# A change to a kernel

A Trainium2 kernel in raw Bass. Each change is traced through the code before it is run; then its result is given, and at the end why.

## The inputs

From the reference program:

~~~python
kernel_name = 'mk_sandwich_d1_jaxref_r8_6a6fe5'
~~~

The reference program's inputs, by name, type and shape:

~~~text
L0_attn_x: float32 [4, 512, 128]
L0_attn_w_qkv: float32 [384, 128]
L0_attn_w_out: float32 [128, 128]
L0_ffn_router_w: float32 [128, 8]
L0_ffn_w1: float32 [8, 128, 128]
L0_ffn_w2: float32 [8, 128, 128]
L0_ffn_shared_gate_up: float32 [128, 256]
L0_ffn_shared_down: float32 [128, 128]
L0_ffn_shared_gate_w: float32 [128, 1]
~~~

## The kernel

This version passes the check below. Parts that the changes do not touch are left out, as marked.

~~~python
import math
from contextlib import ExitStack
import concourse.bass as bass
from concourse import mybir
F32 = mybir.dt.float32
F32R = mybir.dt.float32r
U32 = mybir.dt.uint32
ACT = mybir.ActivationFunctionType
ALU = mybir.AluOpType
AX = mybir.AxisListType
P = 128
B, T, D = 4, 512, 128
NT = T // P
HT = NT // 2
H, HD = 16, 8
G = 4
HG = H // G
KEYS = 64
KB = NT * KEYS
SNAKE = 23
E = 8
RC = E + 2
VW = 32
QSCALE = float(HD) ** -0.5
EPS = 1e-5
ADDED = 4
TANH = 4
MROW = 96
C_ID, C_SEL = 0, P
C_HM = C_SEL + G * 8 * 32
C_ONE = C_HM + HG
C_VM = C_ONE + G * HG
C_VB = C_VM + 2
C_IO = C_VB + VW
C_END = C_IO + E
def snake_parts():
    rows = T // SNAKE
    return rows - rows % 2, rows * SNAKE
def hidden_bank(n):
    if n == E + 4:
        return 1
    return 4 + n % 2 if n < E + 2 else (2, 4, 3)[(n - E - 2) % 3]
def output_bank(m, tile=0):
    if m == (E + 1) * B - 1 and tile >= HT:
        return 0
    return (3, 0)[m % 2] if m < E + 1 else 5 + (m - E - 1) % 3
def scalar_k(b, k):
    return k in ((-1, 1, 3) if b == B - 1 else (-1, 1, 3, 5))
def weighted(m, tiles=NT):
    b, k = m // (E + 1), m % (E + 1) - 1
    mine = [(c, j) for c in range(B) for j in range(-1, E) if scalar_k(c, j) == scalar_k(b, k)]
    return "yb" if scalar_k(b, k) else "ya", NT * mine.index((b, k)) + tiles
def made(b, k):
    if b == 0:
        return ("sh0", k + 2) if k < TANH else ("sh", k - TANH + 1)
    return "sh", E - TANH + (E + 1) * (b - 1) + k + 2
def program(nc, x, w_qkv, w_out, router_w, w1, w2, gate_up, down, gate_w, consts, out):
    rows, tail = snake_parts()
    with ExitStack() as ctx:
        def sb(name, shape, dt=F32):
            return ctx.enter_context(nc.sbuf_tensor(name, shape, dt))
        def sem(name):
            return ctx.enter_context(nc.semaphore(name))
        cst = sb("cst", [P, C_END])
        sel = sb("sel", [P, G, 8, 32], F32R)
        X = sb("X", [P, B, NT, D])
        XN = sb("XN", [P, 2, NT, D])
        xTh = sb("xTh", [P, T], F32R)
        xTl = sb("xTl", [P, T], F32R)
        wqkv_n = sb("wqkv_n", [P, 3, D])
        wqkvh = sb("wqkvh", [P, 3, D], F32R)
        wqkvl = sb("wqkvl", [P, 3, D], F32R)
        wout_n = sb("wout_n", [P, D])
        woT = sb("woT", [P, D])
        qch = sb("qch", [P, T], F32R)
        qcl = sb("qcl", [P, T], F32R)
        kch = sb("kch", [P, KB], F32R)
        kcl = sb("kcl", [P, KB], F32R)
        xkh = sb("xkh", [P, NT, P], F32R)
        xkl = sb("xkl", [P, NT, P], F32R)
        Qs = sb("Qs", [P, 2, G, T], F32R)
        Ks = sb("Ks", [P, G, KB], F32R)
        Kb = sb("Kb", [P, 2, G, NT, HG, KEYS], F32R)
        Vb = sb("Vb", [P, 2, NT, H // 2, VW])
        AVs = sb("AVs", [P, 2, 2 * P])
        kone = sb("kone", [P, G, HG, KEYS], F32R)
        negm = sb("negm", [P, 2, NT, H])
        Mq = sb("Mq", [P, 2, NT, P], F32R)
        Pr = sb("Pr", [P, 4, 4, P])
        rden = sb("rden", [P, 2, 2, H, 2])
        Y = sb("Y", [P, NT, D])
        O = sb("O", [P, 2, NT, D])
        oT = sb("oT", [P, T])
        TR = sb("TR", [P, B, NT, D])
        X3 = sb("X3", [P, NT, D])
        XH = sb("XH", [P, B, T], F32R)
        XL = sb("XL", [P, B, T], F32R)
# ... lines 98 to 100 left out
        w2n = sb("w2n", [P, E, D])
        gun = sb("gun", [P, 2, D])
        guh = sb("guh", [P, 2, D], F32R)
        gul = sb("gul", [P, 2, D], F32R)
        dwn = sb("dwn", [P, D])
        rwn = sb("rwn", [P, RC])
        rwh = sb("rwh", [P, RC], F32R)
        rwl = sb("rwl", [P, RC], F32R)
        hs0 = sb("hs0", [P, 4, T])
        th = XN[:].rearrange("p n t d -> p n (t d)")
        hs = Pr[:].rearrange("p n j q -> p n (j q)")
        acc = X
        Tm = sb("Tm", [P, 3, NT, D])
        FO = XN
        LG = sb("LG", [P, B, NT, RC])
        DL = sb("DL", [P, B, NT, E + 1])
        EX = sb("EX", [P, B, NT, E + 1])
        EZ = sb("EZ", [P, B, NT])
        PB = sb("PB", [P, B, NT, E])
        M8 = sb("M8", [P, B, NT, 8])
        I8 = sb("I8", [P, B, NT, 8], U32)
        EQ = sb("EQ", [P, B, 2, NT, E])
        CW = sb("CW", [P, B, NT, E])
        nmx = sb("nmx", [P, B, 3, NT])
        SG = sb("SG", [P, B, NT])
        mh = sb("mh", [P, B, NT])
        ST = sb("ST", [P, 4, B, NT, 6])
        MV = sb("MV", [P, 4, B, NT, 2])
        VE = sb("VE", [P, 4, B, NT])
        RS = sb("RS", [P, 4, B, NT])
        NM = sb("NM", [P, 4, B, NT])
# ... lines 132 to 134 left out
        ps = [ctx.enter_context(nc.psum_tensor(f"bank{i}", [P, 512], F32)) for i in range(8)]
        S1, S2 = ps[0:2], ps[2:4]
        PA, PBk = ps[4], ps[5]
        PC, PD = ps[6], ps[7]
        names = ("yz ld_cst ld_wqkv ld_wout ld_w1 ld_w2 ld_gu ld_dwn ld_rw "
                 "selr kones vones mzero nhalf_set base_set wT woT_ps wTh wTl woTr "
                 "w1hs w1ls guhs guls rwhs rwls rwz "
                 "xn xT_ps xh xl qc xk qh ql kc kh kl v_ps vb qs_ps qs_a qs_d ks_ps ks kb_d "
                 "s1 mx mq mT_ps mev_a mev_d s2 ex pv avc at rd on oT_ps oTs y tr x3n x3T_ps x3h x3l rt lg "
                 "nx dl ez sm pb m8 i8 eq cw sg "
                 "yc h th_s sh0 sh hp ys ya yb pa fa f1 f2 mh_s step").split()
        S = {n: sem(n) for n in names}
        ld_x = [sem(f"ld_x{b}") for b in range(B)]
        st, ag, ve, pw, nm = ([sem(f"{n}{k}") for k in range(4)] for n in ("st", "ag", "ve", "pw", "nm"))
        stored = [sem(f"stored{b}") for b in range(B)]
        ld_id, kdma = sem("ld_id"), sem("kdma")
        ident = cst[:, C_ID:C_ID + P]
        x_v = x.rearrange("b (t p) d -> b p t d", p=P)
        out_v = out.rearrange("b (t p) d -> b p t d", p=P)
        def bank(t, n, w=P):
            return t[:, 0:n * w].rearrange("p (n w) -> p n w", n=n)
        def y_bank(b):
            return PA if b + 1 < B - 1 else S1[0]
        def x3_bank(b):
            return PA if b + 2 < B - 1 else S1[1]
        def s2_bank(n):
            return n % 2 if n < 8 * (B - 1) else 0
        def snake(src, dst):
            s = src[:, 0:rows * SNAKE].rearrange("p (r two c) -> p r two c", two=2, c=SNAKE)
            d = dst[:, 0:rows * SNAKE].rearrange("p (r two c) -> p r two c", two=2, c=SNAKE)
            return [(s[:, :, 0], d[:, :, 0]), (s[:, :, 1, ::-1], d[:, :, 1]), (src[:, tail:T], dst[:, tail:T])]
        def wait_made(engine, b, k):
            name, value = made(b, k)
            engine.wait_ge(S[name], value)
        def wait_weighted(engine, m):
            name, value = weighted(m)
            engine.wait_ge(S[name], value)
        block = ctx.enter_context(nc.Block())
        @block.sync
        def _(sp):
# ... lines 175 to 178 left out
            for b in range(2, B):
                sp.dma_start(X[:, b], x_v[b]).then_inc(ld_x[b], 16)
            sp.dma_start(rwn[:, 0:E], router_w).then_inc(S["ld_rw"], 16)
            sp.dma_start(rwn[:, E:E + 1], gate_w).then_inc(S["ld_rw"], 16)
            sp.dma_start(gun[:], gate_up.rearrange("d (c f) -> d c f", c=2)).then_inc(S["ld_gu"], 16)
            sp.dma_start(w1n[:], w1.rearrange("e d f -> d e f")).then_inc(S["ld_w1"], 16)
# ... lines 185 to 187 left out
            for u in range(2):
                for s in range(NT):
                    sp.dma_start(Kb[MROW:P, u, :, s].bitcast(F32), kone[MROW:P].bitcast(F32)).then_inc(kdma, 16)
            for b in range(B - 1):
                sp.wait_ge(S["f2"], NT * (b + 1))
# ... lines 193 to 200 left out
        def _(pool):
            nc.gpsimd.memset(nhalf[:], -0.5).then_inc(S["nhalf_set"], 1)
            nc.gpsimd.memset(base[:, :, 0:E], math.e).then_inc(S["base_set"], 1)
            nc.gpsimd.memset(base[:, :, E:E + 1], 1 / math.e).then_inc(S["base_set"], 1)
            nc.gpsimd.memset(rwn[:, E + 1:RC], 0.0).then_inc(S["rwz"], 1)
            nc.gpsimd.memset(Mq[:].bitcast(F32), 0.0).then_inc(S["mzero"], 1)
            def w_low(lo, full, hi, hs_, n, signal):
                pool.wait_ge(hs_, n)
                nc.gpsimd.tensor_tensor(lo, full, hi.bitcast(F32), ALU.subtract).then_inc(signal, 1)
            def key_columns(b):
                if b >= 1:
                    pool.wait_ge(S["v_ps"], b)
                for to, src, done in ((xkh, xTh, "xh"), (xkl, xTl, "xl")):
                    pool.wait_ge(S[done], 3 * (b + 1))
                    nc.gpsimd.tensor_copy(
                        to[:].rearrange("p s (two k) -> p s two k", two=2),
                        src[:, 0:T:2].rearrange("p (s k) -> p s k", s=NT).unsqueeze(2)
                        .to_broadcast([P, NT, 2, KEYS])).then_inc(S["xk"], 1)
            def router_exp(b):
                pool.wait_ge(S["base_set"], 2)
                pool.wait_ge(S["dl"], 2 * (b + 1))
                nc.gpsimd.tensor_tensor(EX[:, b], base[:], DL[:, b], ALU.pow).then_inc(S["ez"], 2)
            def powers(k, b):
                pool.wait_ge(ve[k], b + 1)
                if k == 0 and b == 0:
                    pool.wait_ge(S["nhalf_set"], 1)
                nc.gpsimd.tensor_tensor(RS[:, k, b], VE[:, k, b], nhalf[:], ALU.pow).then_inc(pw[k], 1)
            powers(0, 0)
            powers(0, 1)
            key_columns(0)
            powers(0, 2)
            key_columns(1)
            powers(0, 3)
            w_low(rwl[:], rwn[:], rwh[:], S["rwhs"], 1, S["rwls"])
            w_low(gul[:], gun[:], guh[:], S["guhs"], 1, S["guls"])
            def add_weighted(b):
                for j in (1, 2) if b < B - 1 else (1,):
                    pool.wait_ge(S["yb"], weighted((E + 1) * b + 2 * j + 2)[1])
                    if j == 2:
                        pool.wait_ge(S["pa"], 2 * b + 1)
                    nc.gpsimd.tensor_tensor(Tm[:, 0], Tm[:, 0], Tm[:, j], ALU.add).then_inc(S["pa"], 1)
            for i in range(B):
                if i >= 1:
                    powers(1, i - 1)
                if i + 2 < B:
                    key_columns(i + 2)
                if i >= 1:
                    powers(2, i - 1)
                if i == B - 1:
                    add_weighted(0)
                if i == 0:
                    w_low(w1l[:], w1n[:], w1h[:], S["w1hs"], 1, S["w1ls"])
            router_exp(B - 2)
            for b in range(B - 1):
# ... lines 255 to 261 left out
            for h in range(2):
                pool.wait_ge(ve[3], B + h)
                nc.gpsimd.tensor_tensor(RS[:, 3, B - 1, HT * h:HT * (h + 1)], VE[:, 3, B - 1, HT * h:HT * (h + 1)],
                                        nhalf[:, 0:HT], ALU.pow).then_inc(pw[3], 1)
        @block.tensor
        def _(pe):
            mm, tp = nc.tensor.matmul, nc.tensor.transpose
            def weights_T():
                pe.wait_ge(ld_id, 16)
                pe.wait_ge(S["ld_wqkv"], 16)
                for c in range(3):
                    i = tp(PC[:, c * P:(c + 1) * P], wqkv_n[:, c], ident)
                i.then_inc(S["wT"], 1)
                pe.wait_ge(S["ld_wout"], 16)
                tp(PD[:, 0:P], wout_n[:], ident).then_inc(S["woT_ps"], 1)
            def warm_up(n, width=T):
                for _ in range(n):
                    mm(S1[0][:, 0:width], Y[:, 0], Y[:].rearrange("p t d -> p (t d)")[:, 0:width], start=True, stop=True)
            def x_T(b):
                if b >= 1:
                    pe.wait_ge(S["qs_a"], 3 * b)
                if b >= 3:
                    pe.wait_ge(S["yc"], b - 2)
                for t in range(NT):
                    pe.wait_ge(S["xn"], NT * b + t + 1)
                    i = tp(PA[:, t * P:(t + 1) * P], XN[:, b % 2, t], ident)
                i.then_inc(S["xT_ps"], 1)
            def split3(out_, wh, wl, vh, vl):
                mm(out_, wh, vh, start=True, stop=False)
                mm(out_, wl, vh, start=False, stop=False)
                return mm(out_, wh, vl, start=False, stop=True)
            def qkv(b):
                pe.wait_ge(S["xh"], 3 * (b + 1))
                pe.wait_ge(S["xl"], 3 * (b + 1))
                if b == 0:
                    pe.wait_ge(S["wTh"], 1)
                    pe.wait_ge(S["wTl"], 1)
                else:
                    pe.wait_ge(S["vb"], 2 * b)
                split3(PBk[:], wqkvh[:, 0], wqkvl[:, 0], xTh[:], xTl[:]).then_inc(S["qc"], 1)
                split3(PA[:, 0:KB], wqkvh[:, 1], wqkvl[:, 1], xTh[:, 0:T:2], xTl[:, 0:T:2]).then_inc(S["kc"], 1)
            def select_k(b):
                if b == 0:
                    pe.wait_ge(S["selr"], 1)
                pe.wait_ge(S["kh"], b + 1)
                pe.wait_ge(S["kl"], b + 1)
                for half in range(2):
                    if half == 1:
                        pe.wait_ge(S["qh"], b + 1)
                        pe.wait_ge(S["ql"], b + 1)
                    for g in (0, 1):
                        o = (PA, PBk)[half][0:MROW, g * KB:(g + 1) * KB]
                        mm(o, sel[:, 2 * half + g, 4:7], kch[:], start=True, stop=False)
                        i = mm(o, sel[:, 2 * half + g, 5:8], kcl[:], start=False, stop=True)
                    i.then_inc(S["ks_ps"], 1)
            def select_q(b, g):
                if g < 2:
                    pe.wait_ge(S["ks"], 2 * b + g + 1)
                else:
                    pe.wait_ge(S["qs_a"], 3 * b + g - 1)
                o = (PA, PBk)[g % 2][0:MROW, :]
                mm(o, sel[:, g, 0:3], qch[:], start=True, stop=False)
                mm(o, sel[:, g, 2:5], qcl[:], start=False, stop=True).then_inc(S["qs_ps"], 1)
            def values(b):
                pe.wait_ge(S["qs_d"], b + 1)
                pe.wait_ge(S["xk"], 2 * b + 2)
                for s in range(NT):
                    o = PBk[:, s * P:(s + 1) * P]
                    mm(o, xkh[:, s], wqkvh[:, 2], start=True, stop=False)
                    mm(o, xkh[:, s], wqkvl[:, 2], start=False, stop=False)
                    i = mm(o, xkl[:, s], wqkvh[:, 2], start=False, stop=True)
                i.then_inc(S["v_ps"], 1)
            def scores_q(b, s, halves=(0, 1)):
                for half in halves:
                    n = (b * NT + s) * 2 + half
                    if half == 0:
                        pe.wait_ge(S["qs_a"], 3 * b + 2)
                        pe.wait_ge(S["kb_d"], HG * (b + 1))
                    else:
                        pe.wait_ge(S["qs_a"], 3 * b + 3)
                        pe.wait_ge(S["qs_d"], b + 1)
                    if n >= 2:
                        pe.wait_ge(S["mx"], n - 1)
                    for j in range(2):
                        g = 2 * half + j
                        i = mm(S1[n % 2][:, j * 256:(j + 1) * 256], Qs[0:MROW, b % 2, g, s * P:(s + 1) * P],
                               Kb[0:MROW, b % 2, g, s], start=True, stop=True)
                    i.then_inc(S["s1"], 1)
            def max_T(b):
                pe.wait_ge(S["mq"], 2 * (b + 1))
                if b >= 1:
                    pe.wait_ge(S["avc"], NT * b)
                for s in range(NT):
                    i = tp(PC[:, s * P:(s + 1) * P], Mq[:, b % 2, s].bitcast(F32), ident)
                i.then_inc(S["mT_ps"], 1)
# ... lines 357 to 370 left out
            def attend(b, s):
                if s == 0:
                    pe.wait_ge(S["mev_a"], 2 * b + 2)
                if NT * b + s >= 1:
                    pe.wait_ge(S["avc"], NT * b + s)
                pe.wait_ge(S["vb"], 2 * (b + 1))
                pe.wait_ge(S["vones"], 2)
                for half in range(2):
# ... lines 379 to 384 left out
            def attend_T(b, s):
                pe.wait_ge(S["avc"], NT * b + s + 1)
                if s == 0 and b >= 1:
                    pe.wait_ge(S["oTs"], b)
                if s == 2:
                    pe.wait_ge(S["on"], 2 * b + 1)
                for half in range(2):
                    c = (s % 2) * 2 * P + half * P
                    i = tp(PD[:, c:c + P], AVs[:, s % 2, half * P:(half + 1) * P], ident)
                i.then_inc(S["at"], 1)
            def output_T(b):
                pe.wait_ge(S["on"], 2 * (b + 1))
                for s in range(NT):
                    i = tp(PD[:, s * P:(s + 1) * P], O[:, b % 2, s], ident)
                i.then_inc(S["oT_ps"], 1)
            def project(b):
                pe.wait_ge(S["oTs"], b + 1)
                if b == 0:
                    pe.wait_ge(S["woTr"], 1)
                if b < B - 2:
                    pe.wait_ge(S["qs_a"], 3 * (b + 3))
                elif b < B - 1:
                    pe.wait_ge(S["mx"], 8 * B)
                else:
                    wait_weighted(pe, E - 1)
                for s in range(NT):
                    i = mm(y_bank(b)[:, s * P:(s + 1) * P], oT[:, s * P:(s + 1) * P], woT[:], start=True, stop=True)
                i.then_inc(S["y"], 1)
            def moe_in(b):
                pe.wait_ge(S["x3n"], NT * (b + 1))
                if b < B - 3:
                    pe.wait_ge(S["yc"], b + 2)
                else:
                    pe.wait_ge(S["mx"], 8 * B)
                if b == B - 1:
                    wait_made(pe, 1, 0)
                for s in range(NT):
                    i = tp(x3_bank(b)[:, s * P:(s + 1) * P], X3[:, s], ident)
                i.then_inc(S["x3T_ps"], 1)
            def router(b):
                pe.wait_ge(S["x3h"], b + 1)
                pe.wait_ge(S["x3l"], b + 1)
                pe.wait_ge(S["rwhs"], 1)
                pe.wait_ge(S["rwls"], 1)
                for s in range(NT):
                    xh, xl = XH[:, b, s * P:(s + 1) * P], XL[:, b, s * P:(s + 1) * P]
                    o = x3_bank(b)[:, s * RC:(s + 1) * RC]
                    mm(o, xh, rwh[:], start=True, stop=False)
                    mm(o, xh, rwl[:], start=False, stop=False)
                    i = mm(o, xl, rwh[:], start=False, stop=True)
                i.then_inc(S["rt"], 1)
            pe.wait_ge(S["yz"], 1)
            warm_up(2)
            weights_T()
            warm_up(1, 256)
            x_T(0)
# ... lines 441 to 490 left out
                attend(i, 3)
                attend_T(i, 3)
            def hidden(n, wh, wl, b):
                if b == 0:
                    if n == 0:
                        pe.wait_ge(S["vb"], 2 * B)
                        pe.wait_ge(S["qs_a"], 3 * B)
                        pe.wait_ge(S["yc"], B - 2)
                        pe.wait_ge(S["lg"], B - 3)
                    elif n == 3:
                        pe.wait_ge(S["hp"], 1)
                    elif n >= 2:
                        wait_made(pe, 0, max(n - 4, -1))
                elif n < E + 5:
# ... lines 505 to 508 left out
                    else:
                        pe.wait_ge(S["lg"], B - 1)
                elif n == E + 7:
                    wait_weighted(pe, E)
                else:
# ... lines 514 to 516 left out
                    else:
                        wait_made(pe, c, max(m - 2, -1))
                split3(ps[hidden_bank(n)][:], wh, wl, XH[:, b], XL[:, b]).then_inc(S["h"], 1)
            def outputs(n, lhs, w):
                if n < E + 1:
# ... lines 522 to 539 left out
            def gate(b):
                hidden((E + 2) * b, guh[:, 0], gul[:, 0], b)
            def up(b):
                hidden((E + 2) * b + 1, guh[:, 1], gul[:, 1], b)
            def expert_h(b, e):
                hidden((E + 2) * b + 2 + e, w1h[:, e], w1l[:, e], b)
            def shared_o(b):
                pe.wait_ge(S["hp"], b + 1)
                outputs((E + 1) * b, (hs0 if b == 0 else hs)[:, 3], dwn[:])
            def expert_o(b, e):
                wait_made(pe, b, e)
                outputs((E + 1) * b + 1 + e, (hs0 if b == 0 else hs)[:, e % 3], w2n[:, e])
# ... lines 552 to 618 left out
        def _(act):
            A = nc.scalar.activation
            act.dma_start(X[:, 0], x_v[0]).then_inc(ld_x[0], 16)
            act.dma_start(cst[:, 0:P], consts[:, 0:P]).then_inc(ld_id, 16)
            def normalise_x(b):
                act.wait_ge(nm[0], b + 1)
                act.wait_ge(ld_x[b], 16)
                if b >= 2:
                    act.wait_ge(S["xT_ps"], b - 1)
                for t in range(NT):
                    A(XN[:, b % 2, t], X[:, b, t], ACT.Identity, scale=RS[:, 0, b, t:t + 1],
                      bias=NM[:, 0, b, t:t + 1]).then_inc(S["xn"], 1)
            def x_high(b):
                act.wait_ge(S["xT_ps"], b + 1)
                if b >= 1:
                    act.wait_ge(S["kc"], b)
                    act.wait_ge(S["xk"], 2 * b)
                for s_, d_ in snake(PA, xTh):
                    A(d_, s_, ACT.Copy).then_inc(S["xh"], 1)
            def max_rows(b):
                act.wait_ge(S["mT_ps"], b + 1)
                if b >= 2:
                    act.wait_ge(S["s2"], 8 * (b - 1))
                for g in range(2):
                    A(Qs[MROW:P, b % 2, g], PC[MROW:P, 0:T], ACT.Copy).then_inc(S["mev_a"], 1)
            def qk_high(b):
                act.wait_ge(S["qc"], b + 1)
                if b >= 1:
                    act.wait_ge(S["qs_ps"], G * b)
                A(qch[:], PBk[:], ACT.Copy, scale=QSCALE).then_inc(S["qh"], 1)
                act.wait_ge(S["kc"], b + 1)
                if b >= 1:
                    act.wait_ge(S["ks_ps"], 2 * b)
                A(kch[:], PA[:, 0:KB], ACT.Copy).then_inc(S["kh"], 1)
            def o_copy(b):
                act.wait_ge(S["oT_ps"], b + 1)
                if b >= 1:
                    act.wait_ge(S["y"], b)
                A(oT[:], PD[:], ACT.Copy).then_inc(S["oTs"], 1)
            def y_copy(b):
                act.wait_ge(S["y"], b + 1)
                if b >= 1:
                    act.wait_ge(S["tr"], NT * b)
                A(Y[:], bank(y_bank(b), NT), ACT.Copy).then_inc(S["yc"], 1)
            def q_rows(b, g):
                if b >= 2:
                    act.wait_ge(S["s2"], 8 * (b - 1))
                act.wait_ge(S["qs_ps"], G * b + g + 1)
                A(Qs[0:MROW, b % 2, g], (PA, PBk)[g % 2][0:MROW, :], ACT.Copy).then_inc(S["qs_a"], 1)
            def k_rows(b, half):
                act.wait_ge(S["ks_ps"], 2 * b + half + 1)
                if b >= 1:
                    act.wait_ge(S["kb_d"], HG * b)
                A(Ks[0:MROW, 2 * half:2 * half + 2], (PA, PBk)[half][0:MROW, :].rearrange(
                    "p (g n) -> p g n", g=2), ACT.Copy).then_inc(S["ks"], 1)
            def v_blocks(b):
                act.wait_ge(S["v_ps"], b + 1)
                if b == 0:
                    act.wait_ge(S["vones"], 2)
                if b >= 2:
                    act.wait_ge(S["pv"], NT * (b - 1))
                v = PBk[:].rearrange("p (j two c) -> p j two c", two=2, c=HD)
                o = Vb[:, b % 2].rearrange("p s j c -> p (s j) c")
                for j in range(2):
                    A(o[:, :, j * HD:(j + 1) * HD], v[:, :, j], ACT.Copy,
                      scale=cst[:, C_VM + j:C_VM + j + 1]).then_inc(S["vb"], 1)
            def attended(b, s):
                n = NT * b + s
                act.wait_ge(S["pv"], n + 1)
                if n >= 2:
                    act.wait_ge(S["at"], n - 1)
                A(AVs[:, s % 2], PC[:, (s % 2) * 2 * P:(s % 2 + 1) * 2 * P], ACT.Copy).then_inc(S["avc"], 1)
            def exps(b, s, halves=(0, 1)):
                for half in halves:
                    n = (b * NT + s) * 2 + half
                    act.wait_ge(S["s2"], n + 1)
                    if n >= 4:
                        act.wait_ge(S["pv"], (n - 4) // 2 + 1)
                    A(Pr[:, n % 4], bank(S2[s2_bank(n)], 4), ACT.Exp).then_inc(S["ex"], 1)
            def normalise_3(b, tiles=range(NT)):
                act.wait_ge(nm[2], b + 1)
                if b >= 1:
                    act.wait_ge(S["x3T_ps"], b)
                for t in tiles:
                    A(X3[:, t], TR[:, b, t], ACT.Identity, scale=RS[:, 2, b, t:t + 1],
                      bias=NM[:, 2, b, t:t + 1]).then_inc(S["x3n"], 1)
            def x3_high(b):
                act.wait_ge(S["x3T_ps"], b + 1)
                A(XH[:, b], x3_bank(b)[:], ACT.Copy).then_inc(S["x3h"], 1)
            def router_exp(b):
                act.wait_ge(S["dl"], 2 * (b + 1))
                A(EX[:, b, :, 0:E], DL[:, b, :, 0:E], ACT.Exp).then_inc(S["ez"], 1)
                A(EX[:, b, :, E:E + 1], DL[:, b, :, E:E + 1], ACT.Exp, scale=-1.0).then_inc(S["ez"], 1)
# ... lines 712 to 714 left out
            act.wait_ge(S["wT"], 1)
            A(wqkvh[:], bank(PC, 3), ACT.Copy).then_inc(S["wTh"], 1)
            x_high(0)
            act.wait_ge(S["woT_ps"], 1)
            A(woT[:], PD[:, 0:P], ACT.Copy).then_inc(S["woTr"], 1)
            act.wait_ge(S["ld_cst"], 16)
            A(kone[MROW:P], cst[MROW:P, C_ONE:C_ONE + G * HG].rearrange("p (g h) -> p g h", g=G).unsqueeze(3)
              .to_broadcast([P - MROW, G, HG, KEYS]), ACT.Copy).then_inc(S["kones"], 1)
            qk_high(0)
            k_rows(0, 0)
            k_rows(0, 1)
            for g in range(G - 1):
                q_rows(0, g)
            normalise_x(1)
            v_blocks(0)
            x_high(1)
            act.wait_ge(S["ld_rw"], 32)
            act.wait_ge(S["rwz"], 1)
            A(rwh[:], rwn[:], ACT.Copy).then_inc(S["rwhs"], 1)
            act.wait_ge(S["ld_gu"], 16)
            A(guh[:], gun[:], ACT.Copy).then_inc(S["guhs"], 1)
            qk_high(1)
            k_rows(1, 0)
            k_rows(1, 1)
            act.wait_ge(S["ld_w1"], 16)
            A(w1h[:], w1n[:], ACT.Copy).then_inc(S["w1hs"], 1)
            normalise_x(2)
            for i in range(B - 1):
# ... lines 743 to 775 left out
            def tanh(k):
                n, m = (0, 0) if k < 0 else (k + 2, k + 1)
                act.wait_ge(S["h"], n + 1)
                if m == 0:
                    act.wait_ge(S["s2"], 8 * (B - 1))
                if m >= 2:
                    act.wait_ge(S["sh0"], m - 1)
                A(th[:, m % 2], ps[hidden_bank(n)][:], ACT.Tanh, scale=0.5).then_inc(S["th_s"], 1)
# ... lines 784 to 812 left out
            def finish_out(b, t0=0, t1=NT):
                act.wait_ge(S["mh_s"], 2 * (b + 1) + (2 if t0 else 0))
                if b >= 2:
                    act.wait_ge(stored[b - 2], 16)
                for t in range(t0, t1):
                    act.wait_ge(S["f1"], NT * b + t + 1)
                    A(FO[:, b % 2, t], acc[:, b, t], ACT.Identity, bias=mh[:, b, t:t + 1]).then_inc(S["f2"], 1)
# ... lines 820 to 872 left out
        def _(dve):
            V = nc.vector
            steps = [0]
            def link(ins):
                steps[0] += 1
                ins.then_inc(S["step"], 1)
                dve.wait_ge(S["step"], steps[0])
            def stats(k, b, tiles, t0=0, t1=NT):
                for t in range(t0, t1):
                    V.bn_stats(ST[:, k, b, t], tiles[t]).then_inc(st[k], 1)
                for t in range(t0, t1):
                    dve.wait_ge(st[k], NT * b + t + 1)
                    V.bn_aggr(MV[:, k, b, t], ST[:, k, b, t]).then_inc(ag[k], 1)
                dve.wait_ge(ag[k], NT * b + t1)
                V.tensor_scalar(VE[:, k, b, t0:t1], MV[:, k, b, t0:t1, 1], EPS, None, ALU.add).then_inc(ve[k], 1)
            def neg_mean(k, b):
                dve.wait_ge(pw[k], b + 1)
                V.scalar_tensor_tensor(out=NM[:, k, b], in0=MV[:, k, b, :, 0], scalar=-1.0, in1=RS[:, k, b],
                                       op0=ALU.mult, op1=ALU.mult).then_inc(nm[k], 1)
            def stats_x(b):
                dve.wait_ge(ld_x[b], 16)
                stats(0, b, [X[:, b, t] for t in range(NT)])
            def x_low(b):
                dve.wait_ge(S["xh"], 3 * (b + 1))
                if b >= 1:
                    dve.wait_ge(S["kc"], b)
                    dve.wait_ge(S["xk"], 2 * b)
                for (s_, d_), (_, h_) in zip(snake(PA, xTl), snake(PA, xTh)):
                    V.tensor_tensor(d_, s_, h_.bitcast(F32), ALU.subtract).then_inc(S["xl"], 1)
            def qk_low(b):
                dve.wait_ge(S["qh"], b + 1)
                V.scalar_tensor_tensor(out=qcl[:], in0=PBk[:], scalar=QSCALE, in1=qch[:].bitcast(F32),
                                       op0=ALU.mult, op1=ALU.subtract).then_inc(S["ql"], 1)
                dve.wait_ge(S["kh"], b + 1)
                V.tensor_tensor(kcl[:], PA[:, 0:KB], kch[:].bitcast(F32), ALU.subtract).then_inc(S["kl"], 1)
            def k_blocks(b):
                dve.wait_ge(S["ks"], 2 * b + 2)
                if b >= 2:
                    dve.wait_ge(S["s2"], 8 * (b - 1))
                for h in range(HG):
                    V.tensor_scalar(Kb[0:MROW, b % 2, :, :, h].rearrange("p g s k -> p (g s) k"),
                                    Ks[0:MROW].bitcast(F32).rearrange("p g (s k) -> p (g s) k", k=KEYS),
                                    cst[0:MROW, C_HM + h:C_HM + h + 1], None, ALU.mult).then_inc(S["kb_d"], 1)
            def max_rows(b):
                dve.wait_ge(S["mev_a"], 2 * b + 1)
                if b >= 2:
                    dve.wait_ge(S["s2"], 8 * (b - 1))
                V.tensor_copy(Qs[MROW:P, b % 2, 2:4], Qs[MROW:P, b % 2, 0:1].bitcast(F32)
                              .to_broadcast([P - MROW, 2, T])).then_inc(S["mev_d"], 1)
            def q_rows(b):
                if b >= 2:
                    dve.wait_ge(S["s2"], 8 * (b - 1))
                dve.wait_ge(S["qs_ps"], G * b + G)
                V.tensor_copy(Qs[0:MROW, b % 2, G - 1], PBk[0:MROW, :]).then_inc(S["qs_d"], 1)
            def maxima(b, s):
                for half in range(2):
                    n = (b * NT + s) * 2 + half
                    dve.wait_ge(S["s1"], n + 1)
                    V.tensor_reduce(negm[:, b % 2, s, 8 * half:8 * half + 8], bank(S1[n % 2], 8, KEYS), AX.X,
                                    ALU.max, negate=True).then_inc(S["mx"], 1)
            def max_split(b):
                dve.wait_ge(S["mx"], 8 * (b + 1))
                if b == 0:
                    dve.wait_ge(S["mzero"], 1)
                V.tensor_copy(Mq[:, b % 2, :, MROW:MROW + H], negm[:, b % 2]).then_inc(S["mq"], 1)
                dve.wait_ge(S["mq"], 2 * b + 1)
                V.tensor_tensor(Mq[:, b % 2, :, MROW + H:P], negm[:, b % 2],
                                Mq[:, b % 2, :, MROW:MROW + H].bitcast(F32), ALU.subtract).then_inc(S["mq"], 1)
            def divide(b, c):
                dve.wait_ge(S["at"], NT * b + 2 * c + 2)
                o = PD[:].rearrange("p (j w) -> p j w", w=VW)
                V.reciprocal(rden[:, b % 2, c], o[:, :, 2 * HD:2 * HD + 2]).then_inc(S["rd"], 1)
                dve.wait_ge(S["rd"], 2 * b + c + 1)
                V.tensor_tensor(O[:, b % 2, 2 * c:2 * c + 2].rearrange("p s (j two d) -> p (s j) two d", two=2, d=HD),
                                o[:, :, 0:2 * HD].rearrange("p j (two d) -> p j two d", two=2),
                                rden[:, b % 2, c].unsqueeze(3).to_broadcast([P, H, 2, HD]),
                                ALU.mult).then_inc(S["on"], 1)
            def residual(b):
                dve.wait_ge(S["yc"], b + 1)
                stats(1, b, [Y[:, t] for t in range(NT)])
            def residual2(b):
                neg_mean(1, b)
                for t in range(NT):
                    V.scalar_tensor_tensor(out=TR[:, b, t], in0=Y[:, t], scalar=RS[:, 1, b, t:t + 1],
                                           in1=X[:, b, t], op0=ALU.mult, op1=ALU.add).then_inc(S["tr"], 1)
                dve.wait_ge(S["tr"], NT * (b + 1))
                stats(2, b, [TR[:, b, t] for t in range(NT)])
            def x3_low(b):
                dve.wait_ge(S["x3h"], b + 1)
                V.tensor_tensor(XL[:, b], x3_bank(b)[:], XH[:, b].bitcast(F32), ALU.subtract).then_inc(S["x3l"], 1)
            def route(b):
                dve.wait_ge(S["rt"], b + 1)
                V.tensor_copy(LG[:, b], bank(x3_bank(b), NT, RC)).then_inc(S["lg"], 1)
                dve.wait_ge(S["lg"], b + 1)
                V.tensor_reduce(nmx[:, b, 0], LG[:, b, :, 0:E], AX.X, ALU.max, negate=True).then_inc(S["nx"], 1)
                dve.wait_ge(S["nx"], b + 1)
                V.tensor_tensor(DL[:, b, :, 0:E], LG[:, b, :, 0:E], nmx[:, b, 0].unsqueeze(2).to_broadcast([P, NT, E]),
                                ALU.add).then_inc(S["dl"], 1)
                V.tensor_copy(DL[:, b, :, E:E + 1], LG[:, b, :, E:E + 1]).then_inc(S["dl"], 1)
            def route2(b):
                def wide(a):
                    return a.unsqueeze(2).to_broadcast([P, NT, E])
                dve.wait_ge(S["ez"], 2 * (b + 1))
                V.tensor_scalar(EZ[:, b], EX[:, b, :, E], 1.0, None, ALU.add).then_inc(S["sm"], 1)
                link(V.tensor_reduce(nmx[:, b, 1], EX[:, b, :, 0:E], AX.X, ALU.add))
                dve.wait_ge(S["sm"], b + 1)
# ... lines 979 to 1002 left out
            dve.wait_ge(S["wTh"], 1)
            V.tensor_tensor(wqkvl[:], bank(PC, 3), wqkvh[:].bitcast(F32), ALU.subtract).then_inc(S["wTl"], 1)
            x_low(0)
            neg_mean(0, 1)
# ... lines 1007 to 1009 left out
            for u in range(2):
                V.tensor_copy(Vb[:, u].rearrange("p s j c -> p (s j) c"), cst[:, C_VB:C_VB + VW].unsqueeze(1)
                              .to_broadcast([P, NT * H // 2, VW])).then_inc(S["vones"], 1)
            k_blocks(0)
            stats_x(2)
# ... lines 1015 to 1053 left out
            def accumulate(b, k):
# ... lines 1055 to 1061 left out
                for t in range(NT):
                    name, value = weighted(n - k + before, t + 1)
                    dve.wait_ge(S[name], value)
                    V.scalar_tensor_tensor(out=acc[:, b, t], in0=ps[output_bank(n)][:, t * P:(t + 1) * P],
                                           scalar=CW[:, b, t, k:k + 1], in1=acc[:, b, t],
                                           op0=ALU.mult, op1=ALU.add).then_inc(S["ya"], 1)
            def add_other(b):
                dve.wait_ge(S["pa"], 2 * (b + 1) - (b == B - 1))
                dve.wait_ge(S["ya"], weighted((E + 1) * b + (ADDED if b == B - 1 else E - 1) + 1)[1])
                V.tensor_tensor(acc[:, b], acc[:, b], Tm[:, 0], ALU.add).then_inc(S["fa"], 1)
            def norm_out(b):
                dve.wait_ge(S["ya"], weighted((E + 1) * b + E)[1])
                dve.wait_ge(S["fa"], b + 1)
                stats(3, b, [acc[:, b, t] for t in range(NT)])
            def last_expert():
                b, k, n = B - 1, E - 1, (E + 1) * B - 1
                dve.wait_ge(S["ya"], weighted(n - 1)[1])
                for h in range(2):
                    dve.wait_ge(S["ys"], n + 1 + h)
                    for t in range(HT * h, HT * (h + 1)):
                        V.scalar_tensor_tensor(out=acc[:, b, t], in0=ps[output_bank(n, t)][:, t * P:(t + 1) * P],
                                               scalar=CW[:, b, t, k:k + 1], in1=acc[:, b, t],
                                               op0=ALU.mult, op1=ALU.add).then_inc(S["ya"], 1)
                    dve.wait_ge(S["ya"], weighted(n, HT * (h + 1))[1])
                    stats(3, b, [acc[:, b, t] for t in range(NT)], HT * h, HT * (h + 1))
            def finish(b, t0=0, t1=NT):
                done = 2 * b + (2 if t0 else 0)
                dve.wait_ge(pw[3], b + (2 if t0 else 1))
                V.tensor_tensor(mh[:, b, t0:t1], MV[:, 3, b, t0:t1, 0], RS[:, 3, b, t0:t1],
                                ALU.mult).then_inc(S["mh_s"], 1)
                for t in range(t0, t1):
                    V.scalar_tensor_tensor(out=acc[:, b, t], in0=acc[:, b, t], scalar=RS[:, 3, b, t:t + 1],
                                           in1=TR[:, b, t], op0=ALU.mult, op1=ALU.add).then_inc(S["f1"], 1)
                    if t == t0:
                        dve.wait_ge(S["mh_s"], done + 1)
                        V.tensor_tensor(mh[:, b, t0:t1], NM[:, 1, b, t0:t1], mh[:, b, t0:t1],
                                        ALU.subtract).then_inc(S["mh_s"], 1)
            def silu_0(k):
                n, m = (0, 0) if k < 0 else (k + 2, k + 1)
                dve.wait_ge(S["th_s"], m + 1)
                if k >= 3:
                    dve.wait_ge(S["ys"], k - 1)
                V.scalar_tensor_tensor(out=hs0[:, k % 3 if k >= 0 else 3], in0=th[:, m % 2], scalar=1.0,
                                       in1=ps[hidden_bank(n)][:], op0=ALU.add, op1=ALU.mult).then_inc(S["sh0"], 1)
            def gated(b):
                n = (E + 2) * b + 1
                dve.wait_ge(S["h"], n + 1)
                wait_made(dve, b, -1)
                h_ = (hs0 if b == 0 else hs)[:, 3]
                V.scalar_tensor_tensor(out=h_, in0=h_, scalar=0.5 if b == 0 else 1.0, in1=ps[hidden_bank(n)][:],
                                       op0=ALU.mult, op1=ALU.mult).then_inc(S["hp"], 1)
# ... lines 1113 to 1188 left out
        half = (p // KEYS == j).astype(np.float32)
# ... lines 1190 to 1193 left out
_INS = ["L0_attn_x", "L0_attn_w_qkv", "L0_attn_w_out", "L0_ffn_router_w", "L0_ffn_w1", "L0_ffn_w2",
        "L0_ffn_shared_gate_up", "L0_ffn_shared_down", "L0_ffn_shared_gate_w"]
def kernel(**inputs):
# ... lines 1197 to 1202 left out
    for n, a in named:
        arrays[f"in_{n}"] = a
        args.append(nc.dram_tensor(f"in_{n}", a.shape, mybir.dt.from_np(a.dtype), kind="ExternalInput").ap())
    out = nc.dram_tensor("out", (B, T, D), F32, kind="ExternalOutput").ap()
# ... lines 1207 to 1210 left out
~~~

## The check

Each version is built for the chip and then run in the instruction-level simulator with its race detector on. The run must end, and the outputs must be finite and agree with the reference within bounds. A version can fail by a data race, a semaphore race, a deadlock, NaN or inf, wrong values, a read of memory that it has not written, or a refusal by the build. The simulator fills memory that was never written with NaN and refuses most reads of bytes that still belong to an earlier tile.

## Change 1, to the kernel above

~~~diff
--- before.py
+++ after.py
@@ -76,8 +76,7 @@
         qcl = sb("qcl", [P, T], F32R)
         kch = sb("kch", [P, KB], F32R)
         kcl = sb("kcl", [P, KB], F32R)
-        xkh = sb("xkh", [P, NT, P], F32R)
-        xkl = sb("xkl", [P, NT, P], F32R)
+        vT = sb("vT", [P, NT, 2, KEYS])
         Qs = sb("Qs", [P, 2, G, T], F32R)
         Ks = sb("Ks", [P, G, KB], F32R)
         Kb = sb("Kb", [P, 2, G, NT, HG, KEYS], F32R)
@@ -104,8 +103,7 @@
         gul = sb("gul", [P, 2, D], F32R)
         dwn = sb("dwn", [P, D])
         rwn = sb("rwn", [P, RC])
-        rwh = sb("rwh", [P, RC], F32R)
-        rwl = sb("rwl", [P, RC], F32R)
+        rws = sb("rws", [P, 2, RC], F32R)
         hs0 = sb("hs0", [P, 4, T])
         th = XN[:].rearrange("p n t d -> p n (t d)")
         hs = Pr[:].rearrange("p n j q -> p n (j q)")
@@ -139,7 +137,7 @@
         names = ("yz ld_cst ld_wqkv ld_wout ld_w1 ld_w2 ld_gu ld_dwn ld_rw "
                  "selr kones vones mzero nhalf_set base_set wT woT_ps wTh wTl woTr "
                  "w1hs w1ls guhs guls rwhs rwls rwz "
-                 "xn xT_ps xh xl qc xk qh ql kc kh kl v_ps vb qs_ps qs_a qs_d ks_ps ks kb_d "
+                 "xn xT_ps xh xl qc kv vtd qh ql kh kl v_ps vb qs_ps qs_a qs_d ks_ps ks kb_d "
                  "s1 mx mq mT_ps mev_a mev_d s2 ex pv avc at rd on oT_ps oTs y tr x3n x3T_ps x3h x3l rt lg "
                  "nx dl ez sm pb m8 i8 eq cw sg "
                  "yc h th_s sh0 sh hp ys ya yb pa fa f1 f2 mh_s step").split()
@@ -207,15 +205,6 @@
             def w_low(lo, full, hi, hs_, n, signal):
                 pool.wait_ge(hs_, n)
                 nc.gpsimd.tensor_tensor(lo, full, hi.bitcast(F32), ALU.subtract).then_inc(signal, 1)
-            def key_columns(b):
-                if b >= 1:
-                    pool.wait_ge(S["v_ps"], b)
-                for to, src, done in ((xkh, xTh, "xh"), (xkl, xTl, "xl")):
-                    pool.wait_ge(S[done], 3 * (b + 1))
-                    nc.gpsimd.tensor_copy(
-                        to[:].rearrange("p s (two k) -> p s two k", two=2),
-                        src[:, 0:T:2].rearrange("p (s k) -> p s k", s=NT).unsqueeze(2)
-                        .to_broadcast([P, NT, 2, KEYS])).then_inc(S["xk"], 1)
             def router_exp(b):
                 pool.wait_ge(S["base_set"], 2)
                 pool.wait_ge(S["dl"], 2 * (b + 1))
@@ -227,11 +216,9 @@
                 nc.gpsimd.tensor_tensor(RS[:, k, b], VE[:, k, b], nhalf[:], ALU.pow).then_inc(pw[k], 1)
             powers(0, 0)
             powers(0, 1)
-            key_columns(0)
             powers(0, 2)
-            key_columns(1)
             powers(0, 3)
-            w_low(rwl[:], rwn[:], rwh[:], S["rwhs"], 1, S["rwls"])
+            w_low(rws[:, 1], rwn[:], rws[:, 0], S["rwhs"], 1, S["rwls"])
             w_low(gul[:], gun[:], guh[:], S["guhs"], 1, S["guls"])
             def add_weighted(b):
                 for j in (1, 2) if b < B - 1 else (1,):
@@ -242,8 +229,6 @@
             for i in range(B):
                 if i >= 1:
                     powers(1, i - 1)
-                if i + 2 < B:
-                    key_columns(i + 2)
                 if i >= 1:
                     powers(2, i - 1)
                 if i == B - 1:
@@ -279,7 +264,7 @@
                     mm(S1[0][:, 0:width], Y[:, 0], Y[:].rearrange("p t d -> p (t d)")[:, 0:width], start=True, stop=True)
             def x_T(b):
                 if b >= 1:
-                    pe.wait_ge(S["qs_a"], 3 * b)
+                    pe.wait_ge(S["qs_d"], b)
                 if b >= 3:
                     pe.wait_ge(S["yc"], b - 2)
                 for t in range(NT):
@@ -296,21 +281,24 @@
                 if b == 0:
                     pe.wait_ge(S["wTh"], 1)
                     pe.wait_ge(S["wTl"], 1)
-                else:
+                split3(PA[:, 0:KB], wqkvh[:, 1], wqkvl[:, 1], xTh[:, 0:T:2], xTl[:, 0:T:2])
+                split3(PA[:, KB:2 * KB], wqkvh[:, 2], wqkvl[:, 2], xTh[:, 0:T:2], xTl[:, 0:T:2]).then_inc(S["kv"], 1)
+                if b >= 1:
                     pe.wait_ge(S["vb"], 2 * b)
                 split3(PBk[:], wqkvh[:, 0], wqkvl[:, 0], xTh[:], xTl[:]).then_inc(S["qc"], 1)
-                split3(PA[:, 0:KB], wqkvh[:, 1], wqkvl[:, 1], xTh[:, 0:T:2], xTl[:, 0:T:2]).then_inc(S["kc"], 1)
             def select_k(b):
                 if b == 0:
                     pe.wait_ge(S["selr"], 1)
                 pe.wait_ge(S["kh"], b + 1)
                 pe.wait_ge(S["kl"], b + 1)
                 for half in range(2):
-                    if half == 1:
+                    if half == 0:
                         pe.wait_ge(S["qh"], b + 1)
                         pe.wait_ge(S["ql"], b + 1)
+                    else:
+                        pe.wait_ge(S["vtd"], b + 1)
                     for g in (0, 1):
-                        o = (PA, PBk)[half][0:MROW, g * KB:(g + 1) * KB]
+                        o = (PBk, PA)[half][0:MROW, g * KB:(g + 1) * KB]
                         mm(o, sel[:, 2 * half + g, 4:7], kch[:], start=True, stop=False)
                         i = mm(o, sel[:, 2 * half + g, 5:8], kcl[:], start=False, stop=True)
                     i.then_inc(S["ks_ps"], 1)
@@ -319,17 +307,13 @@
                     pe.wait_ge(S["ks"], 2 * b + g + 1)
                 else:
                     pe.wait_ge(S["qs_a"], 3 * b + g - 1)
-                o = (PA, PBk)[g % 2][0:MROW, :]
+                o = (PBk, PA)[g % 2][0:MROW, :]
                 mm(o, sel[:, g, 0:3], qch[:], start=True, stop=False)
                 mm(o, sel[:, g, 2:5], qcl[:], start=False, stop=True).then_inc(S["qs_ps"], 1)
             def values(b):
-                pe.wait_ge(S["qs_d"], b + 1)
-                pe.wait_ge(S["xk"], 2 * b + 2)
+                pe.wait_ge(S["qs_a"], 3 * b + 3)
                 for s in range(NT):
-                    o = PBk[:, s * P:(s + 1) * P]
-                    mm(o, xkh[:, s], wqkvh[:, 2], start=True, stop=False)
-                    mm(o, xkh[:, s], wqkvl[:, 2], start=False, stop=False)
-                    i = mm(o, xkl[:, s], wqkvh[:, 2], start=False, stop=True)
+                    i = tp(PBk[:, s * P:(s + 1) * P], vT[:, s].rearrange("p two k -> p (two k)"), ident)
                 i.then_inc(S["v_ps"], 1)
             def scores_q(b, s, halves=(0, 1)):
                 for half in halves:
@@ -402,7 +386,7 @@
                 if b == 0:
                     pe.wait_ge(S["woTr"], 1)
                 if b < B - 2:
-                    pe.wait_ge(S["qs_a"], 3 * (b + 3))
+                    pe.wait_ge(S["qs_d"], b + 3)
                 elif b < B - 1:
                     pe.wait_ge(S["mx"], 8 * B)
                 else:
@@ -428,10 +412,9 @@
                 pe.wait_ge(S["rwls"], 1)
                 for s in range(NT):
                     xh, xl = XH[:, b, s * P:(s + 1) * P], XL[:, b, s * P:(s + 1) * P]
-                    o = x3_bank(b)[:, s * RC:(s + 1) * RC]
-                    mm(o, xh, rwh[:], start=True, stop=False)
-                    mm(o, xh, rwl[:], start=False, stop=False)
-                    i = mm(o, xl, rwh[:], start=False, stop=True)
+                    o = x3_bank(b)[:, 2 * s * RC:2 * (s + 1) * RC]
+                    mm(o, xh, rws[:].rearrange("p two c -> p (two c)"), start=True, stop=False)
+                    i = mm(o[:, 0:RC], xl, rws[:, 0], start=False, stop=True)
                 i.then_inc(S["rt"], 1)
             pe.wait_ge(S["yz"], 1)
             warm_up(2)
@@ -494,7 +477,7 @@
                 if b == 0:
                     if n == 0:
                         pe.wait_ge(S["vb"], 2 * B)
-                        pe.wait_ge(S["qs_a"], 3 * B)
+                        pe.wait_ge(S["qs_d"], B)
                         pe.wait_ge(S["yc"], B - 2)
                         pe.wait_ge(S["lg"], B - 3)
                     elif n == 3:
@@ -631,8 +614,7 @@
             def x_high(b):
                 act.wait_ge(S["xT_ps"], b + 1)
                 if b >= 1:
-                    act.wait_ge(S["kc"], b)
-                    act.wait_ge(S["xk"], 2 * b)
+                    act.wait_ge(S["qc"], b)
                 for s_, d_ in snake(PA, xTh):
                     A(d_, s_, ACT.Copy).then_inc(S["xh"], 1)
             def max_rows(b):
@@ -642,14 +624,19 @@
                 for g in range(2):
                     A(Qs[MROW:P, b % 2, g], PC[MROW:P, 0:T], ACT.Copy).then_inc(S["mev_a"], 1)
             def qk_high(b):
+                act.wait_ge(S["kv"], b + 1)
+                if b >= 1:
+                    act.wait_ge(S["ks_ps"], 2 * b)
+                A(kch[:], PA[:, 0:KB], ACT.Copy).then_inc(S["kh"], 1)
                 act.wait_ge(S["qc"], b + 1)
                 if b >= 1:
                     act.wait_ge(S["qs_ps"], G * b)
                 A(qch[:], PBk[:], ACT.Copy, scale=QSCALE).then_inc(S["qh"], 1)
-                act.wait_ge(S["kc"], b + 1)
+                act.wait_ge(S["kl"], b + 1)
                 if b >= 1:
-                    act.wait_ge(S["ks_ps"], 2 * b)
-                A(kch[:], PA[:, 0:KB], ACT.Copy).then_inc(S["kh"], 1)
+                    act.wait_ge(S["v_ps"], b)
+                A(vT[:], PA[:, KB:2 * KB].rearrange("p (s k) -> p s k", s=NT).unsqueeze(2)
+                  .to_broadcast([P, NT, 2, KEYS]), ACT.Copy).then_inc(S["vtd"], 1)
             def o_copy(b):
                 act.wait_ge(S["oT_ps"], b + 1)
                 if b >= 1:
@@ -664,12 +651,12 @@
                 if b >= 2:
                     act.wait_ge(S["s2"], 8 * (b - 1))
                 act.wait_ge(S["qs_ps"], G * b + g + 1)
-                A(Qs[0:MROW, b % 2, g], (PA, PBk)[g % 2][0:MROW, :], ACT.Copy).then_inc(S["qs_a"], 1)
+                A(Qs[0:MROW, b % 2, g], (PBk, PA)[g % 2][0:MROW, :], ACT.Copy).then_inc(S["qs_a"], 1)
             def k_rows(b, half):
                 act.wait_ge(S["ks_ps"], 2 * b + half + 1)
                 if b >= 1:
                     act.wait_ge(S["kb_d"], HG * b)
-                A(Ks[0:MROW, 2 * half:2 * half + 2], (PA, PBk)[half][0:MROW, :].rearrange(
+                A(Ks[0:MROW, 2 * half:2 * half + 2], (PBk, PA)[half][0:MROW, :].rearrange(
                     "p (g n) -> p g n", g=2), ACT.Copy).then_inc(S["ks"], 1)
             def v_blocks(b):
                 act.wait_ge(S["v_ps"], b + 1)
@@ -730,7 +717,7 @@
             x_high(1)
             act.wait_ge(S["ld_rw"], 32)
             act.wait_ge(S["rwz"], 1)
-            A(rwh[:], rwn[:], ACT.Copy).then_inc(S["rwhs"], 1)
+            A(rws[:, 0], rwn[:], ACT.Copy).then_inc(S["rwhs"], 1)
             act.wait_ge(S["ld_gu"], 16)
             A(guh[:], gun[:], ACT.Copy).then_inc(S["guhs"], 1)
             qk_high(1)
@@ -895,16 +882,15 @@
             def x_low(b):
                 dve.wait_ge(S["xh"], 3 * (b + 1))
                 if b >= 1:
-                    dve.wait_ge(S["kc"], b)
-                    dve.wait_ge(S["xk"], 2 * b)
+                    dve.wait_ge(S["qc"], b)
                 for (s_, d_), (_, h_) in zip(snake(PA, xTl), snake(PA, xTh)):
                     V.tensor_tensor(d_, s_, h_.bitcast(F32), ALU.subtract).then_inc(S["xl"], 1)
             def qk_low(b):
+                dve.wait_ge(S["kh"], b + 1)
+                V.tensor_tensor(kcl[:], PA[:, 0:KB], kch[:].bitcast(F32), ALU.subtract).then_inc(S["kl"], 1)
                 dve.wait_ge(S["qh"], b + 1)
                 V.scalar_tensor_tensor(out=qcl[:], in0=PBk[:], scalar=QSCALE, in1=qch[:].bitcast(F32),
                                        op0=ALU.mult, op1=ALU.subtract).then_inc(S["ql"], 1)
-                dve.wait_ge(S["kh"], b + 1)
-                V.tensor_tensor(kcl[:], PA[:, 0:KB], kch[:].bitcast(F32), ALU.subtract).then_inc(S["kl"], 1)
             def k_blocks(b):
                 dve.wait_ge(S["ks"], 2 * b + 2)
                 if b >= 2:
@@ -923,7 +909,7 @@
                 if b >= 2:
                     dve.wait_ge(S["s2"], 8 * (b - 1))
                 dve.wait_ge(S["qs_ps"], G * b + G)
-                V.tensor_copy(Qs[0:MROW, b % 2, G - 1], PBk[0:MROW, :]).then_inc(S["qs_d"], 1)
+                V.tensor_copy(Qs[0:MROW, b % 2, G - 1], PA[0:MROW, :]).then_inc(S["qs_d"], 1)
             def maxima(b, s):
                 for half in range(2):
                     n = (b * NT + s) * 2 + half
@@ -962,7 +948,8 @@
                 V.tensor_tensor(XL[:, b], x3_bank(b)[:], XH[:, b].bitcast(F32), ALU.subtract).then_inc(S["x3l"], 1)
             def route(b):
                 dve.wait_ge(S["rt"], b + 1)
-                V.tensor_copy(LG[:, b], bank(x3_bank(b), NT, RC)).then_inc(S["lg"], 1)
+                V.tensor_reduce(LG[:, b], x3_bank(b)[:, 0:2 * NT * RC].rearrange("p (s two c) -> p s c two", s=NT, two=2),
+                                AX.X, ALU.add).then_inc(S["lg"], 1)
                 dve.wait_ge(S["lg"], b + 1)
                 V.tensor_reduce(nmx[:, b, 0], LG[:, b, :, 0:E], AX.X, ALU.max, negate=True).then_inc(S["nx"], 1)
                 dve.wait_ge(S["nx"], b + 1)
~~~

### Trace

1. The diff, in order.
 - `xkh`, `xkl` go; `vT` [128, 4, 2, 64] fp32 arrives. `rwh`/`rwl` become halves of `rws` [128, 2, 10].
 - Semaphores `kc`, `xk` go; `kv`, `vtd` arrive.
 - Pool loses `key_columns`; its `w_low` for the router writes `rws[:, 1]`.
 - `x_T` waits on `qs_d` instead of `qs_a`.
 - `qkv` writes K and V-transposed into the halves of PA, signals `kv`, then writes Q into PBk.
 - `select_k`, `select_q`, `k_rows`, both `q_rows` swap PA and PBk. `values` becomes four transposes of `vT`.
 - `project` and `hidden` replace `qs_a` by `qs_d`.
 - `router` writes 20 columns per tile; `route` sums pairs with `tensor_reduce`.
 - `x_high`/`x_low` wait on `qc`; `qk_high`/`qk_low` take K first, and ACT copies V into `vT`.

2. Values of V. Before, `mm(o, xkh[:, s], wqkvh[:, 2])` gave [key, feature]. Now `split3(PA[:, KB:2 * KB], wqkvh[:, 2], ...xTh[:, 0:T:2]...)` gives [feature, 256 keys], with the same three product terms. The ACT copy views column 64s+k as (s, k) and repeats it over `two`. `tp(PBk[:, s * P:(s + 1) * P], vT[:, s]...)` returns 128 rows, the 64 keys twice, by 128 features. The deleted copy used the same (s, two, k) layout, so `v_blocks` sees the same bank. `vT`, `ident` and PBk are all fp32, so the transposed words are not narrow, and the output is one 2 KiB bank.

3. Does the V group's `start=True` spoil K in PA? The Trainium skill's PSUM page says the flag clears written bits over the bank but no data. K's three matmuls are already issued and nothing accumulates into columns 0:256 afterwards. K data survives.

4. PA, traced for b=0. Transposes fill it (`xT_ps`=1). ACT and then DVE read it (`xh`=3, `xl`=3), and `qkv(0)` waits for both. `kv`=1 comes on the last V matmul; TensorE matmuls complete in order by the tensor engine page, so K is covered. ACT reads K (`kh`=1); DVE waits `kh` and reads K (`kl`=1); ACT waits `kl` before reading V (`vtd`=1). The two engines therefore never read PA together. `select_k` half 1 writes PA after `pe.wait_ge(S["vtd"], b + 1)`, having already waited `kh`, `kl`. `k_rows(0,1)` reads it to `ks`=2; `select_q` g=1 waits 2. ACT reads g=1 to `qs_a`=2; g=3 waits 3·0+3−1=2. DVE reads g=3 from PA to `qs_d`=1, and `x_T(1)` waits 1. Each handover is paired.

5. PBk, b=0. Q is written (`qc`=1); ACT reads to `qh`, DVE then to `ql`; `select_k` half 0 waits both. `k_rows(0,0)` gives `ks`=1 for g=0; `qs_a`=1 releases g=2; g=2's copy makes `qs_a`=3, and `values(0)` waits 3. `v_blocks(0)` raises `vb` to 2, which `qkv(1)` waits just before its Q matmul. For b=2: g=0 waits `ks` 5, g=2 waits `qs_a` 7, `values` waits 9, and `qkv(3)` waits `vb` 6. For b=3 `values` waits 12. While ACT reads V in PA, DVE may be reading Q in PBk: different banks, no collision.

6. SBUF reuse. `vT` is overwritten in `qk_high(b)` after `v_ps` ≥ b, so `values(b-1)` has read it. Its first reader follows `select_k` half 1, whose `vtd` wait is on the same PE stream, provided `values` stays after it; its own `qs_a` 3b+3 also follows `vtd` on ACT. `kch` waits `ks_ps` ≥ 2b and `qch` waits `qs_ps` ≥ 4b; `kcl` and `qcl` inherit those through `kh` and `qh`. `xTh`/`xTl` are rewritten after `qc` ≥ b; Q is now the last matmul of `qkv`, so K and V reads are finished too. The Pool readers of these buffers are gone, which is why the `xk` wait can go.

7. Could the reordered waits form a cycle inside a batch? ACT: K copy needs `kv` only; Q copy needs `qc`; V copy needs `kl`. DVE: `kl` needs `kh` only, `ql` needs `qh`. `select_k` needs `qh`, `ql`, `kh`, `kl`, then `vtd`. ACT reaches `vtd` before `k_rows` and needs nothing from `select_k(b)`. No cycle.

8. Does `x_T(b)` on `qs_d` ≥ b invite a cycle? It needs DVE `q_rows(b-1)` ahead of `x_low(b)`. For b=1, ACT prints `v_blocks(0)` before `x_high(1)`; the old `values(0)` needed `qs_d` ≥ 1, so in the old kernel `x_low(1)` could not precede `q_rows(0)` without hanging. The order therefore already held for b=1. For b=2 and 3 the calls lie in left-out lines (PE 441 to 490, ACT 743 to 775, DVE 1015 to 1053). The same holds there if ACT repeats that order. Likewise `project(0)` on `qs_d` 3 and `project(1)` on `qs_d` 4 rest on DVE order not shown; the old `values(2)` and `values(3)` already demanded those counts before their `vb`.

9. Later users of PA. `y_bank(0)`, `y_bank(1)` and `x3_bank(0)` are PA. `project(0)` waits `qs_d` 3, the new last read of PA in batch 2; `x_T(3)` also keeps `yc` ≥ 1. `project(1)` waits `qs_d` 4, `moe_in(0)` waits `yc` 2. `hidden` 0 into PA waits `qs_d` 4, `yc` 2 and `lg` 1, where `lg` now follows the reducing read. Hidden 1 uses PBk, covered by `vb` 8.

10. Router. For s=0 the columns are 0:20, for s=3 they are 60:80. The first matmul writes xh·hi in 0:10 and xh·lo in 10:20 and sets bits; the second adds xl·hi to 0:10 without `start`, so it accumulates. The next tile's `start` clears bits only after this tile is complete. No matmul with `stop=True` writes columns 10:20; the PSUM page states that the last flag has no effect on hardware, and `rt` orders the read. The view "p s c two" sums columns c and 10+c into LG [128, 4, 10]: the same three terms as before. DVE has one PSUM input and an fp32 SBUF output, so it is legal. `rws[:, 0]` is written before `rwhs`, `rws[:, 1]` before `rwls`, and `router` waits both.

11. Legality and space. The ACT copy reads PSUM with a repeated middle dimension and writes fp32 SBUF; `kone` is filled with a pattern of the same rank. SBUF falls by 4 KiB for `xkh`/`xkl` and rises by 2 KiB for `vT`. No printed line still names `kc`, `xk`, `rwh`, `rwl`, `xkh` or `xkl`; the left-out lines cannot be checked for that.

12. Weighing. No fault was found in data flow, banks or counts. The riskiest new access is `select_k` half 1 overwriting PA while V sits there; `pe.wait_ge(S["vtd"], b + 1)` closes it. The remaining doubt is queue order in left-out loops (step 8). The forecast is a pass.

Verdict before the run: it passes the check (chance of passing: 87 in 100).

### Result

The version passed the check. It also gave the right result on a Trainium2 chip.

## Why change 1 passed

A near version failed with a data race:

~~~text
PsumBankConflict: PSUM bank conflict (core 0): Activation READ(bank4) and the earlier PE WRITE(bank4) both use PSUM bank 4, partitions 0-31, and nothing orders them: the earlier instruction is PE instruction #18 and engine Activation is only synchronized with PE instructions through #15.
Prior Instruction I-189 :  PE Matmult out=[dt.float32@bank4_set+256:[[512, 128], [1, 256]]] in=[dt.float32r@xTl_set:[[512, 128], [2, 256]], dt.float32r@wqkvh_set+256:[[384, 128], [1, 128]]] start_tensor_calc=False stop_tensor_calc=True tile_size=(128, 128) tile_position=(0, 0)  update:S[vt]++1
[cut]
~~~

From that version to this one (the hunks that bear on the fault; 8 others are left out):

~~~diff
--- before.py
+++ after.py
@@ -282,6 +282,6 @@
                     pe.wait_ge(S["wTh"], 1)
                     pe.wait_ge(S["wTl"], 1)
-                split3(PA[:, 0:KB], wqkvh[:, 1], wqkvl[:, 1], xTh[:, 0:T:2], xTl[:, 0:T:2]).then_inc(S["kc"], 1)
-                split3(PA[:, KB:2 * KB], wqkvh[:, 2], wqkvl[:, 2], xTh[:, 0:T:2], xTl[:, 0:T:2]).then_inc(S["vt"], 1)
+                split3(PA[:, 0:KB], wqkvh[:, 1], wqkvl[:, 1], xTh[:, 0:T:2], xTl[:, 0:T:2])
+                split3(PA[:, KB:2 * KB], wqkvh[:, 2], wqkvl[:, 2], xTh[:, 0:T:2], xTl[:, 0:T:2]).then_inc(S["kv"], 1)
                 if b >= 1:
                     pe.wait_ge(S["vb"], 2 * b)
@@ -624,17 +625,17 @@
                     A(Qs[MROW:P, b % 2, g], PC[MROW:P, 0:T], ACT.Copy).then_inc(S["mev_a"], 1)
             def qk_high(b):
-                act.wait_ge(S["kc"], b + 1)
+                act.wait_ge(S["kv"], b + 1)
                 if b >= 1:
                     act.wait_ge(S["ks_ps"], 2 * b)
                 A(kch[:], PA[:, 0:KB], ACT.Copy).then_inc(S["kh"], 1)
-                act.wait_ge(S["vt"], b + 1)
+                act.wait_ge(S["qc"], b + 1)
+                if b >= 1:
+                    act.wait_ge(S["qs_ps"], G * b)
+                A(qch[:], PBk[:], ACT.Copy, scale=QSCALE).then_inc(S["qh"], 1)
+                act.wait_ge(S["kl"], b + 1)
                 if b >= 1:
                     act.wait_ge(S["v_ps"], b)
                 A(vT[:], PA[:, KB:2 * KB].rearrange("p (s k) -> p s k", s=NT).unsqueeze(2)
                   .to_broadcast([P, NT, 2, KEYS]), ACT.Copy).then_inc(S["vtd"], 1)
-                act.wait_ge(S["qc"], b + 1)
-                if b >= 1:
-                    act.wait_ge(S["qs_ps"], G * b)
-                A(qch[:], PBk[:], ACT.Copy, scale=QSCALE).then_inc(S["qh"], 1)
             def o_copy(b):
                 act.wait_ge(S["oT_ps"], b + 1)
~~~

The delicate place is PA, `ps[4]`, which now holds K in columns 0:256 and V in 256:512. The line that keeps it right is the single signal `.then_inc(S["kv"], 1)` on the V `split3`, paired with `act.wait_ge(S["kv"], b + 1)` before `qk_high` reads K.

In the near version K's `split3` incremented `kc`, and ACT waited only on `kc` before reading `PA[:, 0:KB]`. PE went straight on to V in the same bank. The message shows that pair: the PE write `bank4_set+256`, `update:S[vt]++1`, is PE #18, and ACT is synchronized only through #15. The V `split3` is three matmuls, so #15 is likely K's last, which carried `kc`. The columns differ; the bank does not. The message and the Trainium skill's PSUM page agree that a bank with the same partitions decides, not the address.

TensorE matmuls complete in program order, by the tensor engine page, so `kv` covers K as well.

A second sharing in the near version, ACT's V copy after `vt` against DVE's K read for `kcl`, is now ordered by `act.wait_ge(S["kl"], b + 1)`. Whether that would have been reported is not run.

The trace in hindsight. The forecast was right. Step 4 decided it: "`kv`=1 comes on the last V matmul" and "ACT waits `kl` before reading V" are two of the orderings that PA needs. Recounted: `ks` 5, `qs_a` 7 and 9, `vb` 6 at batches 2 and 3; router columns 60:80 for the last tile; 4 KiB removed against 2 KiB added.

Step 12 ranked the `vtd` wait as the riskiest place; the near version raised `vtd` too, as the hunk shows, and failed earlier, at the K read. Step 8 rested on left-out loops for batches 2 and 3, and step 11 on unseen names; the passing run settles both for the simulator, and the stated chip result was right too.

To carry over. When two matmul results are packed into one PSUM bank on the same partitions, check that the first reader of either half waits for the last matmul into the whole bank, or that the later matmul waits for that reader, and that readers of the two halves on different engines are ordered.
